# A change to a kernel

A Trainium2 kernel in Tile for eight cores. Each change is traced through the code before it is run; then its result is given, and at the end why.

## The inputs

From the reference program:

~~~python
kernel_name = 'mk_xattn_seq_d2_seqx_r4_8c29da'
~~~

The reference program's inputs, by name, type and shape, before any split over the cores:

~~~text
x: bfloat16 [2, 512, 320]
ctx_768: bfloat16 [2, 1024, 192]
L0_xattn_w_q: bfloat16 [320, 320]
L0_xattn_w_k: bfloat16 [192, 320]
L0_xattn_w_v: bfloat16 [192, 320]
L0_xattn_w_k_dis: bfloat16 [192, 320]
L0_xattn_w_v_dis: bfloat16 [192, 320]
L0_xattn_w_out: bfloat16 [320, 320]
L0_xattn_b_out: bfloat16 [320]
L1_xattn_Wq: bfloat16 [320, 320]
L1_xattn_Wk: bfloat16 [192, 320]
L1_xattn_Wv: bfloat16 [192, 320]
L1_xattn_Wo: bfloat16 [320, 320]
L1_xattn_bo: bfloat16 [320]
~~~

## The kernel

This version passes the check below.

~~~python
import contextlib
import concourse.bass as bass
from concourse import mybir
from concourse.kernels.custom_comms.operand import get_peer_info
from concourse.libnrt import PhysicalAddress, logical_to_physical_core_id
BF = mybir.dt.bfloat16
F32 = mybir.dt.float32
ALU = mybir.AluOpType
ACT = mybir.ActivationFunctionType
ET = mybir.EngineType
PS = bass.MemoryType.PSUM
EC = [(0, 112), (112, 112), (224, 96)]
SHIFT = 48.0
LOW, HIGH = 1e-33, 1e29
def input_shard_spec():
    return {
        "x": ("core_a", ("core_b", "hbm"), None),
        "ctx_768": ("core_a", None, None),
    }
def kernel(tc, ins, outs):
    nc = tc.nc
    out = outs[0]
    x, ctx = ins["x"], ins["ctx_768"]
    ctx0 = ctx[0, :, :]
    with (
        tc.tile_pool(name="const", bufs=1) as cp,
        tc.tile_pool(name="work", bufs=1) as wp,
        tc.tile_pool(name="pt", bufs=14) as ptp,
        tc.manual_schedule(),
        contextlib.ExitStack() as stack,
        contextlib.ExitStack() as kv_done,
    ):
        x_sb = cp.tile([128, 320], BF, name="x_sb")
        tok = cp.tile([128, 192], BF, name="tok")
        wq0 = cp.tile([112, 3, 320], BF, name="wq0")
        wkd = cp.tile([96, 2, 320], BF, name="wkd")
        wk0 = cp.tile([96, 2, 320], BF, name="wk0")
        wvd = cp.tile([96, 2, 320], BF, name="wvd")
        wv0 = cp.tile([96, 2, 320], BF, name="wv0")
        wout = cp.tile([80, 4, 320], BF, name="wout")
        ctx_sb = cp.tile([128, 2, 192], BF, name="ctx_sb")
        wk1 = cp.tile([96, 2, 384], BF, name="wk1")
        wq1 = cp.tile([112, 3, 384], BF, name="wq1")
        wv1 = cp.tile([96, 2, 320], BF, name="wv1")
        wo = cp.tile([128, 3, 320], BF, name="wo")
        b0 = cp.tile([128, 320], BF, name="b0")
        sel0 = cp.tile([128, 128], BF, name="sel0")
        k_sl = [cp.tile([128, 3, 256], BF, name=f"k{d}") for d in range(4)]
        v_sl = [cp.tile([128, 2, 20, 17], BF, name=f"v{d}") for d in range(4)]
        every = cp.tile([128, 8, 320], BF, name="every")
        kbd = cp.tile([80, 4, 2, 48], BF, name="kbd")
        vbd = cp.tile([80, 4, 2, 48], BF, name="vbd")
        def rows(eng, t, w):
            eng.dma_start(out=t[:, 0:2, 0:320], in_=w[0:224, :].rearrange("(c p) e -> p c e", p=112))
            eng.dma_start(out=t[0:96, 2, 0:320], in_=w[224:320, :])
        def dcs(eng, t, w):
            eng.dma_start(out=t[:, :, 0:320], in_=w[:, :].rearrange("(c p) e -> p c e", p=96))
        zero = cp.tile([128, 512], BF, name="zero")
        ones = cp.tile([128, 512], BF, name="ones")
        ot = cp.tile([128, 3, 128], BF, name="ot")
        eps = cp.tile([128, 512], BF, name="eps")
        tot = cp.tile([128, 2], BF, name="tot")
        ident = cp.tile([128, 128], BF, name="ident")
        nc.vector.memset(zero[:], 0.0)
        nc.vector.memset(tok[64:128, :], 0.0)
        nc.vector.memset(tok[32:64, :], 0.0)
        nc.vector.memset(b0[:], 0.0)
        nc.scalar.preload_act_table_set("natural_log_exp_and_others")
        quarter = nc.scalar.partition_id() % 4
        nc.scalar.dma_start(out=ctx_sb[:], in_=ctx0[bass.ds(quarter * 256, 256), :].rearrange("(p b) c -> p b c", b=2))
        nc.sync.dma_start(out=x_sb[:], in_=x[0, :, :])
        nc.gpsimd.dma_start(out=tok[0:32, :], in_=ctx0[0:32, :])
        nc.gpsimd.dma_start(out=tok[32:48, :], in_=ctx0[1008:1024, :])
        nc.gpsimd.memset(ident[:], 1.0)
        nc.gpsimd.affine_select(out=ident[:], in_=ident[:], compare_op=ALU.is_equal, fill=0.0, base=0,
                                pattern=[[-1, 128]], channel_multiplier=1)
        rows(nc.sync, wq0, ins["L0_xattn_w_q"])
        dcs(nc.sync, wkd, ins["L0_xattn_w_k_dis"])
        dcs(nc.sync, wk0, ins["L0_xattn_w_k"])
        dcs(nc.sync, wvd, ins["L0_xattn_w_v_dis"])
        dcs(nc.sync, wv0, ins["L0_xattn_w_v"])
        nc.sync.dma_start(out=wout[:], in_=ins["L0_xattn_w_out"][:, :].rearrange("(c p) e -> p c e", p=80))
        nc.sync.dma_start(out=b0[0:1, :], in_=ins["L0_xattn_b_out"][:].unsqueeze(0))
        nc.sync.dma_start(out=b0[1:2, :], in_=ins["L1_xattn_bo"][:].unsqueeze(0))
        dcs(nc.sync, wk1, ins["L1_xattn_Wk"])
        rows(nc.sync, wq1, ins["L1_xattn_Wq"])
        dcs(nc.sync, wv1, ins["L1_xattn_Wv"])
        mq = cp.tile([128, 8], F32, name="mq")
        nc.gpsimd.memset(mq[:], 1.0)
        nc.gpsimd.affine_select(out=mq[:], in_=mq[:], compare_op=ALU.is_ge, fill=0.0, base=0,
                                pattern=[[-16, 8]], channel_multiplier=1)
        nc.gpsimd.affine_select(out=mq[:], in_=mq[:], compare_op=ALU.is_ge, fill=0.0, base=15,
                                pattern=[[16, 8]], channel_multiplier=-1)
        mqp = cp.tile([128, 2], F32, name="mqp")
        mpar = cp.tile([80, 2], F32, name="mpar")
        nc.gpsimd.memset(mpar[:], 1.0)
        nc.gpsimd.affine_select(out=mpar[:, 1:2], in_=mpar[:, 1:2], compare_op=ALU.is_ge, fill=0.0, base=-40,
                                pattern=[[0, 1]], channel_multiplier=1)
        nc.gpsimd.affine_select(out=mpar[:, 0:1], in_=mpar[:, 0:1], compare_op=ALU.is_ge, fill=0.0, base=39,
                                pattern=[[0, 1]], channel_multiplier=-1)
        b16 = cp.tile([96, 6], BF, name="b16")
        nc.gpsimd.memset(b16[:], 2.0)
        nc.gpsimd.memset(b16[:, 2:3], 1.0)
        nc.gpsimd.memset(b16[:, 5:6], 1.0)
        nc.gpsimd.affine_select(out=b16[:], in_=b16[:], compare_op=ALU.is_ge, fill=0.0, base=0,
                                pattern=[[-16, 6]], channel_multiplier=1)
        nc.gpsimd.affine_select(out=b16[:], in_=b16[:], compare_op=ALU.is_ge, fill=0.0, base=15,
                                pattern=[[16, 6]], channel_multiplier=-1)
        nc.vector.memset(vbd[:, 2:4, :, :], 0.0)
        nc.vector.memset(ot[64:128, 0, :], 0.0)
        nc.vector.memset(wo[64:128, 0, :], 0.0)
        nc.gpsimd.memset(eps[:].bitcast(F32), 0.0)
        nc.gpsimd.memset(eps[0:1, 0:340].rearrange("p (h d) -> p h d", d=17)[:, :, 16:17], 1e-36)
        nc.vector.memset(ones[:], 1.0)
        nc.vector.memset(sel0[:], 0.0)
        nc.vector.memset(sel0[0:1, :], 1.0)
        nc.vector.memset(wk1[:, :, 320:384], 0.0)
        nc.vector.memset(wq1[:, :, 320:384], 0.0)
        nc.vector.memset(v_sl[0][:, :, :, 16:17], 1.0)
        def open_exchange():
            nonlocal kv
            nc.gpsimd.memset(every[:].rearrange("p r e -> p (r e)").bitcast(F32), 0.0)
            kv = kv_done.enter_context(tc.collective(
                replica_groups=[list(range(8))], sems=7,
                shared_outs=[t[:] for d in (1, 2, 3) for t in (k_sl[d], v_sl[d])] + [every[:]]))
            w1o = ins["L1_xattn_Wo"]
            nc.sync.dma_start(out=wo[0:64, 0, :], in_=w1o[0:64, :])
            nc.sync.dma_start(out=wo[:, 1:3, :], in_=w1o[64:320, :].rearrange("(c p) e -> p c e", p=128))
        kv = None
        xt = wp.tile([112, 3, 128], BF, name="xt")
        tokT = wp.tile([96, 2, 3, 16], BF, name="tokT")
        qt = wp.tile([80, 4, 128], BF, name="qt")
        e0t = wp.tile([96, 4, 128], BF, name="e0t")
        r0 = wp.tile([128, 4, 6], BF, name="r0")
        r16 = wp.tile([128, 4, 6, 16], BF, name="r16")
        p0 = wp.tile([96, 4, 128], BF, name="p0")
        vw = wp.tile([96, 4, 320], BF, name="vw")
        ctxT = wp.tile([96, 2, 256], BF, name="ctxT")
        x1t = wp.tile([112, 3, 128], BF, name="x1t")
        qp = wp.tile([128, 3, 2, 128], BF, name="qp")
        def q1_mm(ps, m):
            for j, (e0, n) in enumerate(EC):
                nc.tensor.matmul(ps, lhsT=wq1[0:n, j, m * 128:(m + 1) * 128], rhs=x1t[0:n, j, :],
                                 start=j == 0, stop=j == 2)
        psX = stack.enter_context(tc.tile_pool(name="psX", bufs=2, space=PS))
        def mbank(shape, dt=F32):
            return psX.tile(shape, dt, name="m", tag="m")
        with tc.tile_pool(name="psF", bufs=2, space=PS) as psF, tc.tile_pool(name="psG", bufs=4, space=PS) as psG:
            def fbank(shape, dt=F32):
                return psF.tile(shape, dt, name="f", tag="f")
            def bank(shape, dt=F32):
                return psG.tile(shape, dt, name="g", tag="g")
            junk = mbank([128, 512])
            def warm(n, cols=512):
                for _ in range(n):
                    nc.tensor.matmul(junk[:, 0:cols], lhsT=zero[:, 0:128], rhs=zero[:, 0:cols], start=True, stop=True)
            warm(4)
            for j, (e0, n) in enumerate(EC):
                xps = bank([112, 128], BF)
                nc.tensor.transpose(xps[0:n, :], x_sb[:, e0:e0 + n], ident[:])
                (nc.vector.tensor_copy if j == 1 else nc.scalar.copy)(xt[0:n, j, :], xps[0:n, :])
            nc.vector.reduce_sum(mqp[:], mq[:].rearrange("p (a k) -> p k a", k=2), axis=mybir.AxisListType.X)
            open_exchange()
            warm(2, 128)
            qps = [fbank([80, 2, 128]) for _ in range(2)]
            def q0_mm(j, ms):
                n = EC[j][1]
                for m in ms:
                    nc.tensor.matmul(qps[m // 2][:, m % 2, :], lhsT=wq0[0:n, j, m * 80:(m + 1) * 80], rhs=xt[0:n, j, :],
                                     start=j == 0 and m % 2 == 0, stop=j == 2 and m % 2 == 1, skip_group_check=True)
            q0_mm(0, range(4))
            tps = bank([96, 2, 128], BF)
            for c in range(2):
                nc.tensor.transpose(tps[:, c, :], tok[:, c * 96:(c + 1) * 96], ident[:])
            nc.vector.tensor_copy(tokT[:], tps[:, :, 0:48].rearrange("p c (s t) -> p c s t", t=16))
            q0_mm(1, range(4))
            def tok_mm(ps, w, ms, ts):
                for i, m in enumerate(ms):
                    for c in range(2):
                        nc.tensor.matmul(ps[:, i, ts, :], lhsT=w[:, c, m * 80:(m + 1) * 80], rhs=tokT[:, c, ts, :],
                                         start=c == 0, stop=c == 1)
            DIS, ANAT = slice(0, 3, 2), slice(1, 2)
            def tok_proj(wdis, wan, ms):
                ps = bank([80, 2, 3, 16])
                tok_mm(ps, wdis, ms, DIS)
                tok_mm(ps, wan, ms, ANAT)
                return ps
            def spread(eng, bd, hf, ps):
                ms = slice(2 * hf, 2 * hf + 2)
                ps = ps[:].rearrange("p m s t -> p m (s t)")
                if eng is nc.scalar:
                    nc.scalar.copy(bd[0:40, ms, 0, :], ps[0:40])
                    nc.scalar.mul(bd[:, ms, 1, :], ps, mpar[:, 1:2])
                else:
                    eng.tensor_tensor(bd[:, ms, :, :], ps.unsqueeze(2).broadcast_to([80, 2, 2, 48]),
                                      mpar[:].unsqueeze(1).unsqueeze(3).broadcast_to([80, 2, 2, 48]), op=ALU.mult)
            kps = [bank([80, 2, 3, 16]) for _ in range(2)]
            for hf in range(2):
                tok_mm(kps[hf], wkd, (2 * hf, 2 * hf + 1), DIS)
            for hf in range(2):
                q0_mm(2, (2 * hf, 2 * hf + 1))
                tok_mm(kps[hf], wk0, (2 * hf, 2 * hf + 1), ANAT)
                nc.scalar.copy(qt[:, 2 * hf:2 * hf + 2, :], qps[hf][:])
                spread(nc.vector, kbd, hf, kps[hf])
            del qps, kps
            cps = mbank([96, 2, 2, 128], BF)
            for c in range(2):
                for b in range(2):
                    nc.tensor.transpose(cps[:, c, b, :], ctx_sb[:, b, c * 96:(c + 1) * 96], ident[:])
            def s0_half(hf):
                s = fbank([96, 2, 128])
                for i in range(2):
                    m = 2 * hf + i
                    nc.tensor.matmul(s[:, i, :], lhsT=kbd[:, m, :, :], rhs=qt[:, m, :], start=True, stop=True)
                nc.scalar.activation(e0t[:, 2 * hf:2 * hf + 2, :], s[:], ACT.Exp, scale=float(40 ** -0.5))
            vps = tok_proj(wvd, wv0, (0, 1))
            s0_half(0)
            spread(nc.vector, vbd, 0, vps)
            vps = tok_proj(wvd, wv0, (2, 3))
            s0_half(1)
            spread(nc.vector, vbd, 1, vps)
            del vps
            def k1_chunks(ms, bank=bank):
                ps = bank([128, len(ms), 256])
                for i, m in enumerate(ms):
                    for c in range(2):
                        nc.tensor.matmul(ps[:, i, :], lhsT=wk1[:, c, m * 128:(m + 1) * 128], rhs=ctxT[:, c, :],
                                         start=c == 0, stop=c == 1)
                return lambda: nc.scalar.copy(k_sl[0][:, ms[0]:ms[0] + len(ms), :], ps[:])
            def vw_block(m):
                ps = bank([96, 320])
                nc.tensor.matmul(ps[:], lhsT=vbd[:, m, :, :], rhs=wout[:, m, :], start=True, stop=True)
                nc.scalar.copy(vw[:, m, :], ps[:])
            lps = mbank([128, 4, 6])
            def l_half(hf):
                l = lps[:, 2 * hf:2 * hf + 2, :]
                for i in range(2):
                    nc.tensor.matmul(l[:, i, :], lhsT=e0t[:, 2 * hf + i, :], rhs=b16[:], start=True, stop=True)
                with nc.allow_low_precision("bf16 softmax normaliser"):
                    nc.vector.reciprocal(r0[:, 2 * hf:2 * hf + 2, :], l)
                nc.vector.tensor_copy(r16[:, 2 * hf:2 * hf + 2, :, :],
                                      r0[:, 2 * hf:2 * hf + 2, :].unsqueeze(3).broadcast_to([128, 2, 6, 16]))
            def x1_mm(lhs, rhs, first=False, last=False):
                for j in (0, 2, 1):
                    e0, n = EC[j]
                    nc.tensor.matmul(x1ps[1][:] if j == 1 else x1ps[0][0:n, j // 2, :], lhsT=lhs(e0, n), rhs=rhs,
                                     start=first and j != 2, stop=last and j != 0, skip_group_check=True)
            def rb_half(hf, bank=bank):
                rb = bank([96, 2, 128])
                for i in range(2):
                    nc.tensor.matmul(rb[:, i, :], lhsT=r16[:, 2 * hf + i, :, :], rhs=ident[:], start=True, stop=True)
                for ms in (slice(0, 2),) if hf == 0 else (slice(2, 3), slice(3, 4)):
                    nc.vector.tensor_tensor(p0[:, ms, :], e0t[:, ms, :], rb[:, ms.start - 2 * hf:ms.stop - 2 * hf, :],
                                            op=ALU.mult)
            vw_block(0)
            l_half(0)
            vw_block(1)
            vw_block(2)
            l_half(1)
            vw_block(3)
            nc.scalar.copy(ctxT[:], cps[:].rearrange("p c b k -> p c (b k)"))
            x1ps = [fbank([112, 2, 128]), fbank([112, 128])]
            rb_half(0)
            x1_mm(lambda e0, n: x_sb[:, e0:e0 + n], ident[:], first=True)
            rb_half(1)
            x1_mm(lambda e0, n: b0[:, e0:e0 + n], sel0[:])
            del cps, lps
            for m in range(4):
                x1_mm(lambda e0, n: vw[:, m, e0:e0 + n], p0[:, m, :], last=m == 3)
            nc.vector.tensor_copy(x1t[:, 0, :], x1ps[0][:, 0, :])
            nc.scalar.copy(x1t[:, 1, :], x1ps[1][:])
            nc.vector.tensor_copy(x1t[0:96, 2, :], x1ps[0][0:96, 1, :])
            k1_chunks((0,), mbank)()
            k1_chunks((1,), bank)()
            def q_out(ps, ms):
                for m in ms:
                    nc.vector.tensor_tensor(qp[:, m, :, :], ps[:, m - ms[0], :].unsqueeze(1).broadcast_to([128, 2, 128]),
                                            mqp[:].unsqueeze(2).broadcast_to([128, 2, 128]), op=ALU.mult)
            q1 = [mbank([128, 1, 128]), mbank([128, 2, 128])]
            q1_mm(q1[0][:, 0, :], 0)
            k1_chunks((2,), bank)()
            for m in (1, 2):
                q1_mm(q1[1][:, m - 1, :], m)
            q_out(q1[0], (0,))
            q_out(q1[1], (1, 2))
        def pa_of(arm, r):
            root = arm.logical - arm.logical % 8
            return PhysicalAddress.from_phys(
                logical_to_physical_core_id(root + r, arm.node_id_4, trn_type="TRN2"), node_id=arm.node_id_4)
        def send(cc, arm, r, dst, src, sem):
            peer = get_peer_info(arm.pa, pa_of(arm, r))
            cc.remote_dma(dst, src, remote_sem=sem, pid=peer.peer_pid, routing_id=peer.peer_routing_id,
                          dma_engine_mask=peer.peer_dma_mask)
        def arrivals(arm, src, dst):
            return bin(get_peer_info(pa_of(arm, src), pa_of(arm, dst)).peer_dma_mask).count("1")
        def exchange(i):
            sl = (k_sl, v_sl)[i]
            inc = set()
            for arm in tc.SwitchCoreId([ET.Pool], n=128):
                rank = arm.logical % 8
                for d in (1, 2, 3):
                    to = rank // 4 * 4 + (rank + d) % 4
                    send(kv, arm, to, sl[d][:], sl[0][:], kv.sems[3 * i + d - 1])
                    inc.add(arrivals(arm, rank, to))
            (inc,) = inc
            for d in (1, 2, 3):
                kv.wait_inc(kv.sems[3 * i + d - 1], inc, acquire=[sl[d][:]])
        exchange(0)
        flag = wp.tile([1, 1], mybir.dt.int32, name="flag")
        def count_safe(c, recip):
            parts, n = recip.shape
            safe = wp.tile([128, n], F32, name=f"safe{c}")
            nc.vector.tensor_scalar(safe[0:parts, :], recip, LOW, None, op0=ALU.is_ge)
            with nc.allow_low_precision("a count up to 256"):
                nc.vector.scalar_tensor_tensor(out=safe[0:parts, :], in0=recip, scalar=HIGH, in1=safe[0:parts, :],
                                               op0=ALU.is_le, op1=ALU.mult, accum_out=tot[0:parts, c:c + 1])
        with tc.tile_pool(name="psS", bufs=2, space=PS, reuse_waits="tile") as psS:
            def v1_block(b):
                ps = mbank([128, 320])
                for c in range(2):
                    nc.tensor.matmul(ps[:], lhsT=ctxT[:, c, b * 128:(b + 1) * 128], rhs=wv1[:, c, :],
                                     start=c == 0, stop=c == 1)
                nc.vector.tensor_copy(v_sl[0][:, b, :, 0:16], ps[:].rearrange("p (h d) -> p h d", d=16))
            fin = []
            def fin_mm(i, lhs, w, first=False, last=False):
                nc.tensor.matmul(fin[i], lhsT=lhs, rhs=w[:, 160 * i:160 * i + 160], start=first, stop=last,
                                 skip_group_check=True)
            def residual(i, part):
                lhs, w = ([(ident[:], x_sb), (ones[:, 0:128], b0)] + [(p0[:, m, :], vw[:, m, :]) for m in range(4)])[part]
                fin_mm(i, lhs, w, first=i == 1 and part == 0)
            o = None
            def open_o():
                nonlocal o
                bank = mbank([128, 512])
                nc.tensor.matmul(bank[:], lhsT=sel0[:], rhs=eps[:], start=True, stop=False, skip_group_check=True)
                o = bank[:, 0:340].rearrange("p (h d) -> p h d", d=17)
                fin.append(bank[:, 340:500])
            side = [
                [lambda: v1_block(0)],
                [lambda: v1_block(1), lambda: exchange(1), open_o],
                [],
                [],
            ] + [[lambda part=part: residual(0, part)] for part in range(6)]
            side[3].append(lambda: count_safe(0, r0[:].rearrange("p m g -> p (m g)")))
            units = [(f, d) for d in (0, 1) for f in range(10)] + [
                (2, 2), (0, 2), (1, 2), (3, 2), (0, 3), (1, 3), (2, 3), (3, 3), (4, 2), (5, 2), (4, 3), (5, 3), (6, 2),
                (6, 3), (7, 2), (7, 3), (8, 2), (9, 2), (8, 3), (9, 3)]
            o_bf = wp.tile([128, 20, 16], BF, name="o_bf")
            rl = wp.tile([128, 20], F32, name="rl")
            och = [(0, 64), (64, 128), (192, 128)]
            left = [8] * 5
            post = []
            def flip(ch):
                c0, n = och[ch]
                t = mbank([128, 128], BF)
                nc.tensor.transpose(t[0:n, :], o_bf[:].rearrange("p h d -> p (h d)")[:, c0:c0 + n], ident[:])
                nc.vector.tensor_copy(ot[0:n, ch, :], t[0:n, :])
            def finish_group(g):
                hs = slice(4 * g, 4 * g + 4)
                nc.vector.reciprocal(rl[:, hs], o[:, hs, 16])
                nc.vector.tensor_tensor(o_bf[:, hs, :], o[:, hs, 0:16],
                                        rl[:, hs].unsqueeze(2).broadcast_to([128, 4, 16]), op=ALU.mult)
            def pv(limit):
                for _ in range(min(limit, len(pend))):
                    f, d, p = pend.pop(0)
                    for b in range(2):
                        for par in range(2):
                            nc.tensor.matmul(o[:, 2 * f + par, :], lhsT=p[:, b, par, :], rhs=v_sl[d][:, b, 2 * f + par, :],
                                             start=False, stop=False, skip_group_check=True)
                    left[f // 2] -= 1
                    if left[f // 2] == 0:
                        finish_group(f // 2)
                        if f // 2 in (0, 2):
                            post.append((f // 4, t + 1))
            sizes = [3] * 13 + [1]
            pend, late = [], []
            pos = 0
            for t, n in enumerate(sizes):
                us = units[pos:pos + n]
                pos += n
                s = psS.tile([128, 3, 2, 2, 128], F32, name="s", tag="s")
                for b in range(2):
                    for i, (f, d) in enumerate(us):
                        rs = slice(32 * (f % 4), 32 * (f % 4) + 32)
                        nc.tensor.matmul(s[:, i, b, :, :], lhsT=k_sl[d][rs, f // 4, b * 128:(b + 1) * 128],
                                         rhs=qp[rs, f // 4, :, :], start=True, stop=True,
                                         tile_position=(32 * (f % 4), 0))
                p = ptp.tile([128, 3, 2, 2, 128], BF, name="p")
                nc.scalar.activation(p[:, 0:n, :, :, :], s[:, 0:n, :, :, :], ACT.Exp, scale=0.25, bias=-SHIFT)
                while post and post[0][1] <= t:
                    flip(post.pop(0)[0])
                if t > 2:
                    pv(6)
                for f in side[t] if t < len(side) else ():
                    f()
                pend.extend(late)
                late = [(f, d, p[:, i, :, :, :]) for i, (f, d) in enumerate(us)]
            fin1 = psS.tile([128, 3, 512], F32, name="fin", tag="s")
            fin.append(fin1[:, 0, 0:160])
            for part in range(6):
                residual(1, part)
            while pend:
                pv(6)
            for ch, _ in post:
                flip(ch)
            for i in range(2):
                for ch in range(2):
                    fin_mm(i, ot[:, ch, :], wo[:, ch, :])
            pend.extend(late)
            pv(6)
            nc.tensor.matmul(fin1[:, 1, 0:128], lhsT=o_bf[:, 12:20, :], rhs=ident[:], start=True, stop=True)
            count_safe(1, rl[:])
            nc.vector.tensor_copy(ot[:, 2, :], fin1[:, 1, 0:128])
            for i in range(2):
                fin_mm(i, ot[:, 2, :], wo[:, 2, :], last=True)
            total = psS.tile([128, 3, 512], F32, name="total", tag="s")
            for c in range(2):
                nc.tensor.matmul(total[0:1, 0, 0:1], lhsT=tot[:, c:c + 1], rhs=ones[:, 0:1], start=c == 0, stop=c == 1)
            mine = wp.tile([128, 320], BF, name="mine")
            nc.vector.tensor_scalar(flag[:], total[0:1, 0, 0:1], 128 * 44 - 0.5, None, op0=ALU.is_lt)
            nc.vector.tensor_copy(mine[:, 0:160], fin[0])
            nc.scalar.copy(mine[:, 160:320], fin[1])
        fixed = wp.tile([128, 320], BF, name="fixed")
        def flag_on(*engines):
            return nc.values_load(flag[:], engines=engines, min_val=0, max_val=1,
                                  skip_runtime_bounds_check_because="it is the result of a comparison")
        with (
            tc.If(flag_on(ET.PE, ET.Activation, ET.DVE) != 0),
            tc.tile_pool(name="safe", bufs=1) as sp,
            tc.tile_pool(name="psA", bufs=1, space=PS) as psA,
            tc.tile_pool(name="psB", bufs=2, space=PS) as psB,
        ):
            def tmp(shape, dt=F32):
                return psB.tile(shape, dt, name="b", tag="b")
            sc = tmp([128, 24, 16])
            for m in range(4):
                nc.tensor.matmul(sc[:, 6 * m:6 * m + 6, :], lhsT=qt[:, m, :], rhs=kbd[:, m, :, :], start=True, stop=True)
            m0 = sp.tile([128, 24], F32, name="m0")
            e0 = sp.tile([128, 24, 16], F32, name="e0")
            pq = sp.tile([128, 24, 16], BF, name="pq")
            gate = sp.tile([128, 8, 3], F32, name="gate")
            nc.vector.memset(gate[:], 0.5)
            nc.vector.memset(gate[:, :, 2:3], 1.0)
            nc.vector.reduce_max(m0[:], sc[:], axis=mybir.AxisListType.X)
            nc.vector.tensor_tensor(e0[:], sc[:], m0[:].unsqueeze(2).broadcast_to([128, 24, 16]), op=ALU.subtract)
            nc.scalar.activation(e0[:], e0[:], ACT.Exp, scale=float(40 ** -0.5))
            nc.vector.reduce_sum(m0[:], e0[:], axis=mybir.AxisListType.X)
            nc.vector.reciprocal(m0[:], m0[:])
            nc.vector.tensor_tensor(m0[:], m0[:], gate[:].rearrange("p h g -> p (h g)"), op=ALU.mult)
            nc.vector.tensor_tensor(pq[:], e0[:], m0[:].unsqueeze(2).broadcast_to([128, 24, 16]), op=ALU.mult)
            p0s = sp.tile([96, 4, 128], BF, name="p0s")
            for m in range(4):
                t = tmp([96, 128], BF)
                nc.tensor.transpose(t[:], pq[:, 6 * m:6 * m + 6, :].rearrange("p g t -> p (g t)"), ident[:])
                nc.vector.tensor_copy(p0s[:, m, :], t[:])
            x1s = sp.tile([112, 3, 128], BF, name="x1s")
            for j, (c0, n) in enumerate(EC):
                t = tmp([112, 128])
                nc.tensor.matmul(t[0:n, :], lhsT=x_sb[:, c0:c0 + n], rhs=ident[:], start=True, stop=False)
                nc.tensor.matmul(t[0:n, :], lhsT=b0[:, c0:c0 + n], rhs=sel0[:], start=False, stop=False)
                for m in range(4):
                    nc.tensor.matmul(t[0:n, :], lhsT=vw[:, m, c0:c0 + n], rhs=p0s[:, m, :], start=False, stop=m == 3)
                nc.vector.tensor_copy(x1s[0:n, j, :], t[0:n, :])
            qs = sp.tile([128, 8, 128], BF, name="qs")
            pr = sp.tile([128, 8, 128], BF, name="pr")
            prT = sp.tile([128, 8, 128], BF, name="prT")
            top = sp.tile([128, 1], F32, name="top")
            os = sp.tile([128, 20, 16], BF, name="os")
            ots = sp.tile([128, 3, 128], BF, name="ots")
            nc.vector.memset(ots[64:128, 0, :], 0.0)
            o = psA.tile([128, 20, 17], F32, name="o")
            for h in range(20):
                if h % 8 == 0:
                    q = tmp([128, 128])
                    for j, (c0, n) in enumerate(EC):
                        nc.tensor.matmul(q[:], lhsT=wq1[0:n, j, h * 16:h * 16 + 128], rhs=x1s[0:n, j, :],
                                         start=j == 0, stop=j == 2)
                    nc.vector.tensor_tensor(qs[:], q[:].unsqueeze(1).broadcast_to([128, 8, 128]),
                                            mq[:].unsqueeze(2).broadcast_to([128, 8, 128]), op=ALU.mult)
                sc = psA.tile([128, 4, 256], F32, name="sc")
                for d in range(4):
                    nc.tensor.matmul(sc[:, d, :], lhsT=qs[:, h % 8, :], rhs=k_sl[d][:, h // 8, :], start=True, stop=True)
                nc.vector.reduce_max(top[:], sc[:].rearrange("p d k -> p (d k)"), axis=mybir.AxisListType.X)
                nc.vector.tensor_scalar(top[:], top[:], -0.25, None, op0=ALU.mult)
                nc.scalar.activation(pr[:].rearrange("p b k -> p (b k)"), sc[:].rearrange("p d k -> p (d k)"), ACT.Exp,
                                     scale=0.25, bias=top[:])
                t = tmp([128, 8, 128], BF)
                for b in range(8):
                    nc.tensor.transpose(t[:, b, :], pr[:, b, :], ident[:])
                nc.vector.tensor_copy(prT[:], t[:])
                for b in range(8):
                    nc.tensor.matmul(o[:, h, :], lhsT=prT[:, b, :], rhs=v_sl[b // 2][:, b % 2, h, :],
                                     start=h == 0 and b == 0, stop=b == 7, skip_group_check=True)
            rs = sp.tile([128, 20], F32, name="rs")
            nc.vector.reciprocal(rs[:], o[:, :, 16])
            nc.vector.tensor_tensor(os[:], o[:, :, 0:16], rs[:].unsqueeze(2).broadcast_to([128, 20, 16]), op=ALU.mult)
            for ch, (c0, n) in enumerate(och):
                t = tmp([128, 128], BF)
                nc.tensor.transpose(t[0:n, :], os[:].rearrange("p h d -> p (h d)")[:, c0:c0 + n], ident[:])
                nc.vector.tensor_copy(ots[0:n, ch, :], t[0:n, :])
            y = tmp([128, 320])
            nc.tensor.matmul(y[:], lhsT=ident[:], rhs=x_sb[:], start=True, stop=False)
            nc.tensor.matmul(y[:], lhsT=ones[:, 0:128], rhs=b0[:], start=False, stop=False)
            for m in range(4):
                nc.tensor.matmul(y[:], lhsT=p0s[:, m, :], rhs=vw[:, m, :], start=False, stop=False)
            for ch in range(3):
                nc.tensor.matmul(y[:], lhsT=ots[:, ch, :], rhs=wo[:, ch, :], start=False, stop=ch == 2)
            nc.vector.tensor_copy(fixed[:], y[:])
        out_v = out.rearrange("b (r p) e -> p (b r) e", p=128)
        for arm in tc.SwitchCoreId([ET.Pool], n=128):
            rank = arm.logical % 8
            with tc.If(flag_on(ET.Pool) != 0):
                nc.gpsimd.tensor_copy(mine[:], fixed[:])
            if rank == 0:
                kv.wait_inc(kv.sems[6], sum(arrivals(arm, r, 0) for r in range(1, 8)), acquire=[every[:]])
            else:
                send(kv, arm, 0, every[:, rank, :], mine[:], kv.sems[6])
        kv_done.close()
        nc.sync.dma_start(out=out_v[:, 0, :], in_=mine[:])
        nc.scalar.dma_start(out=out_v[:, 1:8, :], in_=every[:, 1:8, :])
~~~

## The check

Each version is built for the chip and then run in the instruction-level simulator with its race detector on. The run must end, and the outputs must be finite and agree with the reference within bounds. A version can fail by a data race, a semaphore race, a deadlock, NaN or inf, wrong values, a read of memory that it has not written, or a refusal by the build. The simulator fills memory that was never written with NaN and refuses most reads of bytes that still belong to an earlier tile. Tile gives a tile its slot at its first write; tiles of one tag take their slots in the order in which the code first writes them, while other ready work may be reordered; a deadlock over slots is found when the kernel is built.

## Change 1, to the kernel above

~~~diff
--- before.py
+++ after.py
@@ -341,18 +341,23 @@
                 [],
                 [],
             ] + [[lambda part=part: residual(0, part)] for part in range(6)]
+            side += [[]] * (12 - len(side))
+            def open_fin1():
+                fin.append(mbank([128, 160])[:])
+            side += [[open_fin1] + [lambda part=part: residual(1, part) for part in range(3)],
+                     [lambda part=part: residual(1, part) for part in range(3, 6)]]
             side[3].append(lambda: count_safe(0, r0[:].rearrange("p m g -> p (m g)")))
             units = [(f, d) for d in (0, 1) for f in range(10)] + [
                 (2, 2), (0, 2), (1, 2), (3, 2), (0, 3), (1, 3), (2, 3), (3, 3), (4, 2), (5, 2), (4, 3), (5, 3), (6, 2),
-                (6, 3), (7, 2), (7, 3), (8, 2), (9, 2), (8, 3), (9, 3)]
+                (6, 3), (7, 2), (8, 2), (7, 3), (8, 3), (9, 2), (9, 3)]
             o_bf = wp.tile([128, 20, 16], BF, name="o_bf")
             rl = wp.tile([128, 20], F32, name="rl")
             och = [(0, 64), (64, 128), (192, 128)]
             left = [8] * 5
             post = []
-            def flip(ch):
+            def flip(ch, t=None):
                 c0, n = och[ch]
-                t = mbank([128, 128], BF)
+                t = mbank([128, 128], BF) if t is None else t
                 nc.tensor.transpose(t[0:n, :], o_bf[:].rearrange("p h d -> p (h d)")[:, c0:c0 + n], ident[:])
                 nc.vector.tensor_copy(ot[0:n, ch, :], t[0:n, :])
             def finish_group(g):
@@ -372,6 +377,7 @@
                         finish_group(f // 2)
                         if f // 2 in (0, 2):
                             post.append((f // 4, t + 1))
+                        break
             sizes = [3] * 13 + [1]
             pend, late = [], []
             pos = 0
@@ -387,30 +393,30 @@
                                          tile_position=(32 * (f % 4), 0))
                 p = ptp.tile([128, 3, 2, 2, 128], BF, name="p")
                 nc.scalar.activation(p[:, 0:n, :, :, :], s[:, 0:n, :, :, :], ACT.Exp, scale=0.25, bias=-SHIFT)
-                while post and post[0][1] <= t:
-                    flip(post.pop(0)[0])
+                if post and post[0] == (0, t):
+                    flip(0)
+                    post.pop(0)
                 if t > 2:
                     pv(6)
                 for f in side[t] if t < len(side) else ():
                     f()
                 pend.extend(late)
                 late = [(f, d, p[:, i, :, :, :]) for i, (f, d) in enumerate(us)]
-            fin1 = psS.tile([128, 3, 512], F32, name="fin", tag="s")
-            fin.append(fin1[:, 0, 0:160])
-            for part in range(6):
-                residual(1, part)
+            for i in range(2):
+                fin_mm(i, ot[:, 0, :], wo[:, 0, :])
+            fin1 = psS.tile([128, 3, 1024], BF, name="fin", tag="s")
             while pend:
                 pv(6)
-            for ch, _ in post:
-                flip(ch)
+                if post:
+                    flip(post.pop(0)[0], fin1[:, 0, 0:128])
+            pend.extend(late)
+            while pend:
+                pv(6)
             for i in range(2):
-                for ch in range(2):
-                    fin_mm(i, ot[:, ch, :], wo[:, ch, :])
-            pend.extend(late)
-            pv(6)
-            nc.tensor.matmul(fin1[:, 1, 0:128], lhsT=o_bf[:, 12:20, :], rhs=ident[:], start=True, stop=True)
+                fin_mm(i, ot[:, 1, :], wo[:, 1, :])
+            nc.tensor.matmul(fin1[:, 1, 0:256].bitcast(F32), lhsT=o_bf[:, 12:20, :], rhs=ident[:], start=True, stop=True)
             count_safe(1, rl[:])
-            nc.vector.tensor_copy(ot[:, 2, :], fin1[:, 1, 0:128])
+            nc.vector.tensor_copy(ot[:, 2, :], fin1[:, 1, 0:256].bitcast(F32))
             for i in range(2):
                 fin_mm(i, ot[:, 2, :], wo[:, 2, :], last=True)
             total = psS.tile([128, 3, 512], F32, name="total", tag="s")
~~~

### Trace

1. The diff, hunk by hunk.
 - `side` is padded to 12 lists; lists 12 and 13 open `fin[1]` as an `m`-tag PSUM bank and run `residual(1, 0..5)` in it.
 - The tail of `units` is reordered: (8,2) before (7,3), (8,3) before (9,2).
 - `flip` takes an optional target tile.
 - `pv` breaks after a group finishes.
 - In the loop only `(0, t)` entries of `post` are flipped.
 - After the loop: the `fin_mm` calls of chunk 0 come first, `fin1` becomes a BF tile [128,3,1024] in tag `s`, `flip(1)` writes its first 128 columns, `pv` runs until `pend` is empty, chunk 1 follows, and the o_bf matmul writes a F32 bitcast of plane 1.

2. Is `side` indexed as intended? The literal has 4 + 6 = 10 lists, so `[[]] * (12 - len(side))` adds two and the next two are indices 12 and 13. `sizes` has 14 entries, so t reaches 13 and both run. The two padding entries are one shared list, but only `side[3]` is appended to, and that is a separate object. `fin` holds `bank[:, 340:500]` from t=1, and `open_fin1` appends the second entry at t=12 before its three residual lambdas. The lambdas look up `fin[1]` when called.

3. Are the units still complete? The last twenty hold d=2 for f=2,0,1,3,4,5,6,7,8,9 and d=3 for f=0..9, each once. Indices of the tail: 24 (0,3), 25 (1,3), 26 (2,3), 27 (3,3), 28–31 for f 4 and 5, 32 (6,2), 33 (6,3), 34 (7,2), 35 (8,2), 36 (7,3), 37 (8,3), 38 (9,2), 39 (9,3). The last unit of each group is therefore 25, 27, 31, 36 and 39, and each group has eight.

4. The first trips of `pv`. Trip t scores units 3t to 3t+2. At t=1 `pend` receives 0–2, at t=2 3–5. At t=3 `pv(6)` pops six, then 6–8 arrive. From t=4 each trip pops three: units 6–8 at t=4, and 24, 25, 26 due at t=10. Nothing reaches zero before 25, so the break does not act earlier.

5. The last trips.
 - t=10: 24 and 25 are popped, group 0 finishes, `post` gets (0, 11), break. `pend` = 26 plus 27–29.
 - t=11: `post[0] == (0, t)` holds, so `flip(0)` runs and is removed. `pv` pops 26 and 27, group 1 finishes, break. `pend` = 28–32.
 - t=12: 28–31 are popped, group 2 finishes, `post` = [(1, 13)], break. `pend` = 32–35.
 - t=13: (1, 13) is not (0, 13), so no flip. 32–35 are popped; no group ends. `pend` = 36–38, `late` = 39.
 The equality test would miss an entry if group 0 ended in another trip, but the count puts it exactly at t=10.

6. After the loop. The first `pv` pops 36, finishes group 3 and breaks; `post` is non-empty, so `flip(1, fin1[:, 0, 0:128])` runs. The second pops 37 and 38; `post` is empty. `late` adds 39, popped by the final loop, and group 4 finishes. All five groups are finished before `o_bf[:, 12:20, :]` and `rl` are read. Chunk 1 covers columns 64 to 191, heads 4 to 11, which are groups 1 and 2; both finished by t=12.

7. Can the `m` slots deadlock? The pool has two. From t=1 `o` holds one until `mine` is copied, since `fin[0]` sits in its bank. The two `v1_block` tiles are earlier and read by VectorE copies. `flip(0)` at t=11 takes the other slot; its last reader is the copy into `ot[0:64, 0, :]`. That copy needs only the transpose and group 0's results, nothing issued at t=12. `open_fin1`'s tile is first written at t=12 by residual part 0 and takes that slot. No later `m` tile is requested inside this phase: `flip(1)` now uses `fin1`, which is what keeps the held slot from blocking. The conditional block uses psA (1 + 2 banks) and psB (2), beside psX's 2: seven, unchanged.

8. Tag `s`: is `fin1` the same size? 3 × 1024 × 2 = 6144 bytes, equal to 3 × 512 × 4 and to `s`. It is three banks, twice over, plus psX's two: eight. The s tiles are numbered 0–13; `fin1` follows, reusing the slot of t=12, whose reader is that trip's Exp, and `total` reuses that of t=13. First writes come in code order, fin1 by the transpose and total after it. Neither Exp waits on a later instruction.

9. Accumulation bits. Does the new `fin[1]` start clear? `first=i == 1 and part == 0` gives start=True on a bank of its own, so no other group's bits are cleared; the Trainium skill's PSUM page says such a start clears the whole 2 KiB bank of the quadrants. Parts 1–5, then chunks 0, 1 and 2 accumulate on it. `fin[0]` still rides on `open_o`'s start over all 512 columns, and its residuals at t=4 to 9 are untouched. The transpose into `fin1` plane 0 and the start=True matmul into plane 1 fall in separate banks (bytes 0 and 2048), and neither is an accumulator bank.

10. Operands. The transpose of bf16 `o_bf` writes a bf16 view, 128 elements at unit step, even and 4-byte aligned, which the skill's PSUM page gives as the case where every element lands in place. `fin1[:, 1, 0:256].bitcast(F32)` is 256 × 2 = 512 bytes = 128 floats at an aligned offset; the matmul gives [128,128], and the copy reads the same view. Both names reach one tile, so the write–read pair is seen by Tile's tracking, as the bitcast memsets of `eps` and `every` already require. Nothing unwritten is read.

11. Is `ot` ready for each use? Chunk 0 is `flip(0)`'s rows plus the memset of rows 64–127; its matmuls stand after the loop, later than the flip. Chunk 1 is read after `flip(1)`'s copy. Chunk 2 is read after its copy. `t` inside `flip` is its own parameter and does not disturb the `t` that `pv` reads.

12. PSUM reads while TensorE writes: `finish_group` reads `o`'s bank while later `pv` and `fin[0]` matmuls target it. They are one tensor, so Tile serialises that bank pair. `fin[1]` is now read by ScalarE from a bank other than `fin[0]`'s.

13. No fault remains. The riskiest new access is residual part 0 into the `m` slot left by `flip(0)`; the (0, 11) flip, one trip before `open_fin1`, and its copy close it. The only residue of doubt is the F32 view of a bf16 PSUM tile. The forecast is a pass.

Verdict before the run: it passes the check (chance of passing: 88 in 100).

### Result

The version passed the check.

## Why change 1 passed

A near version read memory that it had not written, or went out of bounds:

~~~text
concourse.bass_interp.WorkerFailure: Worker process crashed during simulation: 1 (exit code 1), 3 (exit code 1), 4 (exit code 1), 5 (exit code 1), 6 (exit code 1), 7 (exit code 1), 8 (exit code 1)
Worker 1 raised RuntimeError: Attempt to read data for sbuf tensor ot_133 (id: 34) accessed memory that's uninitialized
(The other workers' errors are in this exception's `raised`, and on stderr.)
~~~

From that version to this one:

~~~diff
--- before.py
+++ after.py
@@ -408,7 +408,6 @@
             while pend:
                 pv(6)
-                if (1, t + 1) in post:
-                    post.clear()
-                    flip(1, fin1[:, 0, 0:128])
+                if post:
+                    flip(post.pop(0)[0], fin1[:, 0, 0:128])
             pend.extend(late)
             while pend:
~~~

The version depends on `flip(1)` running before `fin_mm(i, ot[:, 1, :], wo[:, 1, :])`, because `flip` is the only writer of chunk 1 of `ot`.

Units 28 to 31 are popped in trip 12. Unit 31 finishes group 2, so `post.append((f // 4, t + 1))` stores (1, 13). In trip 13 the loop tests `post[0] == (0, t)`; (1, 13) does not match, so the entry stays. After the loop `t` is still 13. The first `pv(6)` pops unit 36 and finishes group 3, and then `if post:` takes whatever entry is left and flips it into `fin1[:, 0, 0:128]`.

The near version tested `(1, t + 1) in post` at this point. That asks for (1, 14), while the list holds (1, 13), so neither `post.clear()` nor `flip` ran. Chunk 1 stayed unwritten, and the later matmul read it. The message names the tensor as `ot_133`, uninitialized; it does not name the reader, but that `fin_mm` is the only reader of chunk 1, and the code writes the other two chunks before they are read.

The rule, that a read of never-written SBUF such as this `fin_mm`'s is refused, comes from the check and the message. The emission counts come from the code. The version on a chip: not run.

The trace in hindsight. The forecast was right. Steps 5 and 6 decided it: they recount to `post` = [(1, 13)] at the end of trip 12, no flip in trip 13, and `flip(1)` after unit 36 finishes group 3. That is exactly the place where the near version broke, although step 13 named the `m` slot of `open_fin1` as the riskiest access instead. One remark in step 5 is false, though nothing turned on it: it says that the equality test would miss the entry if group 0 ended in another trip. The key is stored as `t + 1`, so the next trip of the loop matches it whichever trip that is; it would be missed only if group 0 ended in the last trip or later, or if another entry stood in front of it in `post`. The pass settles for the simulator the doubt of step 13 about the F32 view of a bf16 PSUM tile, and the slot orders of steps 7 and 8.

To carry over. When a change defers work through a list keyed by a build-time loop counter and drains it after the loop, compute the stored key and the counter's final value by hand, and check that each deferred writer is emitted before its reader.
